# A change to a kernel

A Trainium2 kernel in raw Bass. Each change is traced through the code before it is run; then its result is given, and at the end why.

## The inputs

From the reference program:

~~~python
kernel_name = 'mk_adj_resnorm_d4_adj_r2_c87d3d'
~~~

The reference program's inputs, by name, type and shape:

~~~text
x: float32 [128, 64, 384]
adj: float32 [128, 64, 64]
L0_gnn_Wq: float32 [384, 384]
L0_gnn_Wk: float32 [384, 384]
L0_gnn_Wv: float32 [384, 384]
L0_gnn_bv: float32 [384]
L0_gnn_Wo: float32 [384, 384]
L0_gnn_bo: float32 [384]
L1_gnn_Wq: float32 [384, 384]
L1_gnn_bq: float32 [384]
L1_gnn_Wk: float32 [384, 384]
L1_gnn_bk: float32 [384]
L1_gnn_Wv: float32 [384, 384]
L1_gnn_bv: float32 [384]
L1_gnn_beta: float32 []
L2_gnn_Wl: float32 [2, 384, 384]
L2_gnn_bl: float32 [2, 384]
L2_gnn_Ws: float32 [2, 384, 384]
L2_gnn_bs: float32 [2, 384]
L2_gnn_Wr: float32 [2, 384, 384]
L2_gnn_br: float32 [2, 384]
L2_gnn_ln_w: float32 [2, 384]
L2_gnn_ln_b: float32 [2, 384]
L3_gnn_Wq: float32 [384, 384]
L3_gnn_Wk: float32 [384, 384]
L3_gnn_Wv: float32 [384, 384]
L3_gnn_bv: float32 [384]
L3_gnn_Wo: float32 [384, 384]
L3_gnn_bo: float32 [384]
~~~

## The kernel

This version passes the check below. Parts that the changes do not touch are left out, as marked.

~~~python
from contextlib import ExitStack
import concourse.bass as bass
from concourse import mybir
F32 = mybir.dt.float32
F32R = mybir.dt.float32r
ALU = mybir.AluOpType
ACT = mybir.ActivationFunctionType
AX = mybir.AxisListType
P = 128
NODES = 64
D = 384
KT = D // P
# ... lines 13 to 15 left out
UNITS = 4
# ... lines 17 to 22 left out
def counted(value):
    return not isinstance(value, int) or value > 0
def inside(index, count):
    return not isinstance(index, int) or 0 <= index < count
def over_groups(eng, groups, group):
    pairs = groups // 2
    for par in range(2):
        group(par, 0, par)
    with eng.Fori(1, pairs - 1) as pair:
        for par in range(2):
            group(pair * 2 + par, pair, par)
    for par in range(2):
        group(groups - 2 + par, pairs - 1, par)
class Shared:
    def __init__(self, nc, ctx, first_mats):
# ... lines 38 to 44 left out
        self.epst = sb("epst", [P, 1])
# ... lines 46 to 55 left out
        with nc.Block() as block:
# ... lines 57 to 60 left out
            def _(pool):
# ... lines 62 to 64 left out
                nc.gpsimd.memset(self.epst[:, :], LN_EPS).then_inc(c_const, 1)
                nc.gpsimd.memset(self.epsi[:, :], LN_EPS_INNER).then_inc(c_const, 1)
                pool.wait_ge(c_const, 5)
                nc.gpsimd.affine_select(out=self.ident[:, :], in_=self.ones[:, :], compare_op=ALU.is_equal, fill=0.0,
# ... lines 69 to 82 left out
    def load(self, sp, mats, free=None):
# ... lines 84 to 88 left out
class Pass:
# ... lines 90 to 93 left out
    def ps(self, name, shape):
# ... lines 95 to 98 left out
def attention_pass(nc, tag, src, dst, adj, weights, scale, transposed, wo, bv, bo, beta, edge_factor, groups,
                   shared, next_mats):
    units = groups * UNITS
# ... lines 102 to 105 left out
    src_u = src.rearrange("(i u p) d -> i u p d", u=UNITS, p=P)
    dst_u = dst.rearrange("(i u p) d -> i u p d", u=UNITS, p=P)
    with ExitStack() as ctx:
# ... lines 109 to 111 left out
        mhalf, epst = shared.mhalf, shared.epst
# ... lines 113 to 130 left out
        oT = [a.sb(f"oT{b}", [P, 2, KT, P], F32R) for b in range(2)] if wo else None
        scaled = None if wo else [a.sb(f"scaled{b}", [P, D]) for b in range(2)]
        xr = [a.sb(f"xr{b}", [P, D]) for b in range(2)]
# ... lines 134 to 136 left out
        ps_s = a.ps("ps_s", [P, 2 * 512])
        logits = ps_s[:, 8:8 + HEADS * HEAD_STEP].rearrange("p (h x) -> p h x", x=HEAD_STEP)
        ps_t = a.ps("ps_t", [P, 2 * 512])
        ps_o = a.ps("ps_o", [P, 512])
        ps_y = a.ps("ps_y", [P, 512])
        ps_p = [a.ps(f"ps_p{b}", [P, 512]) for b in range(2)]
# ... lines 143 to 148 left out
        s_xr = [a.sem(f"s_xr{b}") for b in range(2)]
# ... lines 150 to 156 left out
        dve_m0, dve_rinv, dve_res, dve_bn, dve_mv, dve_y = (
            a.sem(x) for x in ("dve_m0", "dve_rinv", "dve_res", "dve_bn", "dve_mv", "dve_y"))
        pool_sub, pool_p, pool_ve, pool_rs, pool_v, pool_xr, pool_res = (
            a.sem(x) for x in ("pool_sub", "pool_p", "pool_ve", "pool_rs", "pool_v", "pool_xr", "pool_res"))
# ... lines 161 to 165 left out
        def exists(i, pos):
            return inside(i + (2 if AHEAD[pos][0] == "x" else 1), groups)
# ... lines 168 to 178 left out
        def _(sp):
# ... lines 180 to 182 left out
                heads = bv.rearrange("(a h o d) -> a h o d", a=1, o=2, d=32)[:, :, odd, :]
                sp.dma_start(bvs[64 * odd:64 * odd + 64, :, 32 * odd:32 * odd + 32],
                             heads.to_broadcast([64, PAIRS, 32])).then_inc(s_small, 16)
            if bo is not None:
                sp.dma_start(bos[:, :], bo.rearrange("(a d) -> a d", a=1).to_broadcast([P, D])).then_inc(s_small, 16)
            for j, b in enumerate(row_bias_cols or ()):
                sp.dma_start(qkb[:, j, :], b.rearrange("(t p) -> p t", p=P),
                             allow_slow_non_contiguous=True).then_inc(s_small, 16)
            if beta is not None:
                sp.dma_start(betas[:, :], beta.to_broadcast([P, 1])).then_inc(s_small, 16)
            sp.dma_start(edge[0][:, :, :], adj_g[0]).then_inc(s_edge[0], 16)
# ... lines 194 to 199 stand in the diff
                    sp.dma_start(dst_u[i, s], yo[s % 2][:, :]).then_inc(s_out[s % 2], 16)
            def group(i, pair, par):
                for s in range(UNITS):
                    n = i * UNITS + s
                    if s == 0 and inside(i + 1, groups):
                        if counted((i - 1) * UNITS + UNITS):
                            sp.wait_ge(dve_sc, (i - 1) * UNITS + UNITS)
                        sp.dma_start(edge[1 - par][:, :, :], adj_g[i + 1]).then_inc(s_edge[1 - par], 16)
# ... lines 208 to 221 stand in the diff
                sp.wait_ge(s_out[b], 16 * (units // 2))
        @block.gpsimd
        def _(pool):
            def rstd(n, b):
                if inside(n, units):
                    pool.wait_ge(dve_mv, n + 1)
                    nc.gpsimd.tensor_tensor(ln[b][:, 8:9], ln[b][:, 7:8], epst[:, :], ALU.add).then_inc(pool_ve, 1)
                    pool.wait_ge(pool_ve, n + 1)
                    nc.gpsimd.tensor_tensor(ln[b][:, 9:10], ln[b][:, 8:9], mhalf[:, :], ALU.pow).then_inc(pool_rs, 1)
            def value_bias(n, par, s):
                pool.wait_ge(act_v, n + 1)
# ... lines 233 to 235 left out
            def output_bias(n, count, b):
                if not inside(n, units) or bo is None:
                    return
                pool.wait_ge(s_xr[b], 16 * (count + 1))
                nc.gpsimd.tensor_tensor(xr[b][:, :], xr[b][:, :], bos[:, :], ALU.add).then_inc(pool_xr, 1)
            def add_rows(n, count, b):
                if not inside(n, units):
                    return
                pool.wait_ge(s_xr[b], 16 * (count + 1))
                pool.wait_ge(dve_o, n + 1)
                if counted(n - 1):
                    pool.wait_ge(dve_y, n - 1)
                nc.gpsimd.tensor_tensor(res[b][:, :], scaled[b][:, :], xr[b][:, :], ALU.add).then_inc(pool_res, 1)
            pool.wait_ge(s_small, 16 * n_small)
# ... lines 250 to 256 stand in the diff
                    nc.gpsimd.tensor_tensor(pr[b][:, :, :], sc[b][:, :, :],
                                            st[b][:, 0, :].unsqueeze(2).to_broadcast([P, HEADS, NODES]),
# ... lines 259 to 276 stand in the diff
            if transposed:
                for m in range(NM):
                    pe.wait_ge(s_raw[m], loaded[m])
                    for t in range(KT):
                        step = m * KT + t
                        if counted(step - 3):
                            pe.wait_ge(dve_w, step - 3)
                        for o in range(KT):
                            last = nc.tensor.transpose(ps_w[step % 4][:, o * P:(o + 1) * P],
                                                       raw[m][:, o, t * P:(t + 1) * P], ident[:, :])
                        last.then_inc(pe_w, 1)
            def rows_T(g, t, bank):
                for u in range(UNITS):
                    last = nc.tensor.transpose(bank[:, u * P:(u + 1) * P], xa[:, u, t * P:(t + 1) * P], ident[:, :])
                last.then_inc(pe_x, 1)
            def ahead(i, par, pos):
# ... lines 293 to 299 left out
                elif kind == "v":
# ... lines 301 to 306 left out
                if kind == "x":
                    pe.wait_ge(s_xa, 16 * (i + 3))
                    rows_T(i + 2, o, bank)
# ... lines 310 to 312 left out
                rows = xT[1 - par]
                if kind == "v":
                    for c, (l, r) in enumerate(SPLIT):
                        for t in range(KT):
                            last = nc.tensor.matmul(bank[:, :D], rows[:, l, t, o * P:(o + 1) * P], W[2][:, r, t, :],
                                                    start=c + t == 0, stop=c == 2 and t == KT - 1)
                else:
                    m = "qk".index(kind)
                    for c, (l, r) in enumerate(SPLIT):
                        for t in range(KT):
                            last = nc.tensor.matmul(bank[:, :], W[m][:, l, t, o * P:(o + 1) * P], rows[:, r, t, :],
                                                    start=c + t == 0, stop=c == 2 and t == KT - 1)
                last.then_inc(pe_p, 1)
            def scores_may(n, i, s):
                if not inside(n, units):
# ... lines 328 to 342 left out
            def probs_T(n, b):
                if not inside(n, units):
                    return
                pe.wait_ge(pool_p if wo else act_e, n + 1)
                for h in range(PAIRS):
                    if h in (0, 4):
                        if counted(2 * n - 1 + (h == 4)):
                            pe.wait_ge(act_pT, 2 * n - 1 + (h == 4))
                    last = nc.tensor.transpose(ps_t[:, h * P:(h + 1) * P], pr[b][:, 2 * h:2 * h + 2, :], ident[:, :])
                    if h in (3, 5):
                        last.then_inc(pe_t, 1)
            def values(n, par, s):
                if not inside(n, units):
                    return
                pe.wait_ge(act_pT, 2 * (n + 1))
                pe.wait_ge(pool_v, n + 1)
                if wo:
                    if counted(n):
                        pe.wait_ge(act_o, n)
                if counted(n):
                    pe.wait_ge(dve_o, n)
                for t in range(KT):
                    for r in range(2):
                        for g in range(GPU):
                            if not wo:
                                h = 2 * t + r
                                last = nc.tensor.matmul(ps_o[g * NODES:(g + 1) * NODES, h * 64:(h + 1) * 64],
                                                        pT[s % 2][:, KT * r + t, g * NODES:(g + 1) * NODES],
                                                        v2[par][:, GPU * s + g, h, :], start=True, stop=True)
                                continue
                            last = nc.tensor.matmul(ps_o[64 * r:64 * r + 64, t * P + g * NODES:t * P + (g + 1) * NODES],
                                                    v2[par][:, GPU * s + g, 2 * t + r, :],
                                                    pT[s % 2][:, KT * r + t, g * NODES:(g + 1) * NODES],
                                                    start=True, stop=True)
                last.then_inc(pe_o, 1)
            def output(n, b):
                if not inside(n, units) or not wo:
                    return
                pe.wait_ge(act_o, n + 1)
                if counted(n):
                    pe.wait_ge(dve_res, n)
                pe.wait_ge(dve_o, n + 1)
                for c, (l, r) in enumerate(SPLIT):
                    for t in range(KT):
                        last = nc.tensor.matmul(ps_y[:, :D], oT[b][:, l, t, :], W[3][:, r, t, :],
                                                start=c + t == 0, stop=c == 2 and t == KT - 1)
                last.then_inc(pe_y, 1)
            pe.wait_ge(s_xa, 16)
            pe.wait_ge(dve_w, steps)
            for t in range(KT):
                if t == 2:
                    pe.wait_ge(dve_x, 1)
                rows_T(0, t, bank_of(1, t - 3))
            for pos in range(len(AHEAD)):
                ahead(-1, 1, pos)
            def fill(i, par, s, c):
                for pos in BETWEEN[s][c]:
                    ahead(i, par, pos)
# ... lines 401 to 424 stand in the diff
        def _(act):
            for step in range(steps):
                m, t = divmod(step, KT)
                if transposed:
                    act.wait_ge(pe_w, step + 1)
                    nc.scalar.activation(W[m][:, 0, t, :], ps_w[step % 4][:, :D], ACT.Copy).then_inc(act_w, 1)
                else:
                    act.wait_ge(s_raw[m], loaded[m])
                    nc.scalar.activation(W[m][:, 0, t, :], raw[m][:, t, :], ACT.Copy).then_inc(act_w, 1)
            if row_bias_cols:
                act.wait_ge(s_small, 16 * n_small)
                act.wait_ge(dve_kb, 2)
            def rows_T(g, gpar, t, bank):
                act.wait_ge(pe_x, KT * g + t + 1)
                nc.scalar.activation(xT[gpar][:, 0, t, :], bank[:, :], ACT.Copy).then_inc(act_x, 1)
            def taken(g, gpar, idx, bank):
                act.wait_ge(pe_p, 10 * g + idx + 1)
                if idx < 6:
                    m, o = divmod(idx, 3)
                    if inside(g - 2, groups):
# ... lines 445 to 470 left out
            def ahead(i, par, pos):
                if exists(i, pos):
                    kind, o = AHEAD[pos]
                    if kind == "x":
                        rows_T(i + 2, par, o, bank_of(par, pos))
                    else:
                        taken(i + 1, 1 - par, {"q": 0, "k": 3, "v": 6}[kind] + o, bank_of(par, pos))
            def fill(i, par, s, c):
                for pos in BETWEEN[s][c]:
                    ahead(i, par, pos)
            for t in range(KT):
                rows_T(0, 0, t, bank_of(1, t - 3))
            for pos in range(len(AHEAD)):
                ahead(-1, 1, pos)
            def probs_T(n, b):
                if not inside(n, units):
                    return
                for half, (lo, hi) in enumerate(((0, 4), (4, 6))):
                    act.wait_ge(pe_t, 2 * n + half + 1)
                    if counted(n - 1):
                        act.wait_ge(pe_o, n - 1)
                    nc.scalar.activation(pT[b][:, lo:hi, :], ps_t[:, lo * P:hi * P].rearrange("p (h q) -> p h q", q=P),
                                         ACT.Copy).then_inc(act_pT, 1)
            def exp(n, b):
                act.wait_ge(pool_sub, n + 1)
                nc.scalar.activation(pr[b][:, :, :], pr[b][:, :, :], ACT.Exp).then_inc(act_e, 1)
            def values(n, b):
                if not inside(n, units) or not wo:
                    return
                act.wait_ge(pe_o, n + 1)
                if counted(n - 1):
                    act.wait_ge(pe_y, n - 1)
                if counted(n - 1):
                    act.wait_ge(dve_o, n - 1)
                nc.scalar.activation(oT[b][:, 0, :, :], ps_o[:, :D].rearrange("p (t q) -> p t q", q=P),
                                     ACT.Copy).then_inc(act_o, 1)
# ... lines 507 to 528 stand in the diff
        def _(dve):
            nc.vector.memset(bvs[:, :, :], 0.0).then_inc(c_zero, 1)
            for step in range(steps):
                m, t = divmod(step, KT)
                dve.wait_ge(act_w, step + 1)
                got = ps_w[step % 4][:, :D] if transposed else raw[m][:, t, :]
                nc.vector.tensor_tensor(W[m][:, 1, t, :], got, W[m][:, 0, t, :].bitcast(F32),
                                        ALU.subtract).then_inc(dve_w, 1)
            def rows_T(g, gpar, t, bank):
                dve.wait_ge(act_x, KT * g + t + 1)
                nc.vector.tensor_tensor(xT[gpar][:, 1, t, :], bank[:, :], xT[gpar][:, 0, t, :].bitcast(F32),
                                        ALU.subtract).then_inc(dve_x, 1)
            def fill(i, par, s):
                for chunk in BETWEEN[s]:
                    for pos in chunk:
                        kind, t = AHEAD[pos]
                        if kind == "x" and exists(i, pos):
                            rows_T(i + 2, par, t, bank_of(par, pos))
            def edges(g, pair, gpar):
                if not inside(g, groups):
                    return
                dve.wait_ge(s_edge[gpar], 16 * (pair + 1))
# ... lines 551 to 558 left out
            def softmax_max(n, par, s):
# ... lines 560 to 569 left out
                if counted(n - 1):
                    dve.wait_ge(pool_p if wo else pool_sub, n - 1)
                nc.vector.tensor_reduce(st[b][:, 0, :], sc[b][:, :, :], AX.X, ALU.max).then_inc(dve_mx, 1)
                if wo:
                    nc.vector.tensor_reduce(st[b][:, 1, :], sc[b][:, :, :], AX.X, ALU.min).then_inc(dve_mn, 1)
            def softmax_sum(n, s):
# ... lines 576 to 578 left out
                if wo:
# ... lines 580 to 593 left out
            def low_part(n, b):
                if not inside(n, units):
                    return
                if not wo:
                    dve.wait_ge(pe_o, n + 1)
                    dve.wait_ge(dve_rinv, n + 1)
                    if counted(n - 1):
                        dve.wait_ge(pool_res, n - 1)
                    heads = scaled[b][:, :].rearrange("p (h d) -> p h d", h=HEADS)
                    rinv = st[b][:, 5, :].unsqueeze(2).to_broadcast([P, HEADS, D // HEADS])
                    nc.vector.tensor_tensor(heads, ps_o[:, :D].rearrange("p (h d) -> p h d", h=HEADS), rinv,
                                            ALU.mult).then_inc(dve_o, 1)
                    return
                dve.wait_ge(act_o, n + 1)
                nc.vector.tensor_tensor(oT[b][:, 1, :, :], ps_o[:, :D].rearrange("p (t q) -> p t q", q=P),
                                        oT[b][:, 0, :, :].bitcast(F32), ALU.subtract).then_inc(dve_o, 1)
            def residual(n, count, b):
                if not inside(n, units):
                    return
                if wo:
                    dve.wait_ge(pe_y, n + 1)
                    dve.wait_ge(pool_xr, n + 1)
                    nc.vector.tensor_tensor(res[b][:, :], ps_y[:, :D], xr[b][:, :], ALU.add).then_inc(dve_res, 1)
                    dve.wait_ge(dve_res, n + 1)
                else:
                    dve.wait_ge(pool_res, n + 1)
                nc.vector.bn_stats(ln[b][:, 0:6], res[b][:, :]).then_inc(dve_bn, 1)
                dve.wait_ge(s_small, 16)
                dve.wait_ge(dve_bn, n + 1)
                nc.vector.bn_aggr(ln[b][:, 6:8], ln[b][:, 0:6]).then_inc(dve_mv, 1)
            def normed(n, count, b):
                if not inside(n, units):
                    return
                dve.wait_ge(pool_rs, n + 1)
                dve.wait_ge(dve_mv, n + 1)
                if counted(16 * count):
                    dve.wait_ge(s_out[b], 16 * count)
                nc.vector.tensor_scalar(yo[b][:, :], res[b][:, :], ln[b][:, 6:7], ln[b][:, 9:10], ALU.subtract,
                                        ALU.mult).then_inc(dve_y, 1)
# ... lines 633 to 635 left out
                for j in range(2):
                    nc.vector.tensor_scalar(kbm[:, j, :], qkb[:, 1, :], even_odd[:, j:j + 1], 0.0, ALU.mult, ALU.add).then_inc(dve_kb, 1)
            for t in range(KT):
                rows_T(0, 0, t, bank_of(1, t - 3))
            edges(0, 0, 0)
            fill(-1, 1, 0)
            fill(-1, 1, 1)
            fill(-1, 1, 2)
            fill(-1, 1, 3)
            ni = [0]
            def group(i, pair, par):
# ... lines 647 to 664 stand in the diff
    nc.all_engine_barrier()
def digcn_pass(nc, tag, src, dst, adj, mats, row_biases, ln_scale, ln_shift, residual_src, groups, shared,
               next_mats):
    units = groups * UNITS
    LEFT, RIGHT, SELF = range(3)
    src_g = src.rearrange("(i u p) d -> i p u d", u=UNITS, p=P)
    adj_g = adj.rearrange("(i u p) k -> i p u k", u=UNITS, p=P)
    dst_u = dst.rearrange("(i u p) d -> i u p d", u=UNITS, p=P)
    ends = residual_src is not None
    if ends:
        res_u = residual_src.rearrange("(i u p) d -> i u p d", u=UNITS, p=P)
    with ExitStack() as ctx:
# ... lines 677 to 679 left out
        mhalf, minus, epst, epsi = shared.mhalf, shared.minus, shared.epst, shared.epsi
# ... lines 681 to 687 left out
        after = a.sb("after", [P, P])
        before = a.sb("before", [P, P])
# ... lines 690 to 710 left out
        xr = [a.sb(f"xr{b}", [P, D]) for b in range(2)]
        c3 = [a.sb(f"c3{b}", [P, D]) for b in range(2)]
        yo = [a.sb(f"yo{b}", [P, D]) for b in range(2)]
        ps_h = [a.ps(f"ps_h{m}", [P, 512]) for m in range(3)]
        ps_c = a.ps("ps_c", [P, 512])
        ps_u = a.ps("ps_u", [P, 512])
        ps_a = a.ps("ps_a", [P, 512])
        ps_x = [a.ps(f"ps_x{b}", [P, 512]) for b in range(2)]
# ... lines 719 to 721 left out
        s_xr = [a.sem(f"s_xr{b}") for b in range(2)]
# ... lines 723 to 731 left out
        dve_c, dve_bn, dve_mv, dve_g, dve_o, dve_r, dve_bn2, dve_mv2 = (
            a.sem(x) for x in ("dve_c", "dve_bn", "dve_mv", "dve_g", "dve_o", "dve_r", "dve_bn2", "dve_mv2"))
        pool_x, pool_h, pool_d, pool_pick, pool_a, pool_ve, pool_rs, pool_ve2, pool_rs2 = (
            a.sem(x) for x in ("pool_x", "pool_h", "pool_d", "pool_pick", "pool_a", "pool_ve", "pool_rs", "pool_ve2", "pool_rs2"))
# ... lines 736 to 742 left out
        @block.sync
        def _(sp):
            sp.dma_start(xa[:, :, :], src_g[0]).then_inc(s_xa, 16)
            sp.dma_start(edge[0][:, :, :], adj_g[0]).then_inc(s_edge[0], 16)
            for row in (0, 32):
                sp.dma_start(brow[row:row + 1, :], row_biases[SELF]).then_inc(s_small, 16)
            for m in (LEFT, RIGHT):
                sp.dma_start(sides[:, m, :], row_biases[m].to_broadcast([P, D])).then_inc(s_small, 16)
            sp.dma_start(gain[:, :], ln_scale.to_broadcast([P, D])).then_inc(s_small, 16)
            sp.dma_start(shift[:, :], ln_shift.to_broadcast([P, D])).then_inc(s_small, 16)
# ... lines 753 to 758 stand in the diff
                    sp.dma_start(dst_u[i, s], yo[s % 2][:, :]).then_inc(s_out[s % 2], 16)
            def group(i, pair, par):
                for s in range(UNITS):
                    n = i * UNITS + s
                    if s == 1 and inside(i + 1, groups):
                        if counted(i):
                            sp.wait_ge(pool_d, i)
                        sp.dma_start(edge[1 - par][:, :, :], adj_g[i + 1]).then_inc(s_edge[1 - par], 16)
                    if s == 1 and inside(i + 2, groups):
# ... lines 768 to 781 stand in the diff
                sp.wait_ge(s_out[b], 16 * (units // 2))
        @block.gpsimd
        def _(pool):
            nc.gpsimd.affine_select(out=after[:, :], in_=ones[:, :], compare_op=ALU.is_gt, fill=0.0,
                                    base=0, pattern=[[-1, P]], channel_multiplier=1).then_inc(c_mask, 1)
            nc.gpsimd.affine_select(out=before[:, :], in_=ones[:, :], compare_op=ALU.is_gt, fill=0.0,
                                    base=0, pattern=[[1, P]], channel_multiplier=-1).then_inc(c_mask, 1)
            nc.gpsimd.tensor_tensor(same[:, :], ident[:, 0:NODES], ident[:, NODES:P], ALU.add).then_inc(c_mask, 1)
            def attention(g, gpar, step):
                if not inside(g, groups):
# ... lines 792 to 798 left out
                elif step == 2:
# ... lines 800 to 813 left out
            def rstd(n, b, eps, at, ready, ve, rs):
                if inside(n, units):
                    pool.wait_ge(ready, n + 1)
                    if ends:
                        nc.gpsimd.tensor_tensor(ln[b][:, at + 4:at + 5], ln[b][:, at:at + 1], minus[:, :], ALU.mult).then_inc(ve, 1)
                    nc.gpsimd.tensor_tensor(ln[b][:, at + 2:at + 3], ln[b][:, at + 1:at + 2], eps[:, :], ALU.add).then_inc(ve, 1)
                    pool.wait_ge(ve, (n + 1) * (2 if ends else 1))
                    nc.gpsimd.tensor_tensor(ln[b][:, at + 3:at + 4], ln[b][:, at + 2:at + 3], mhalf[:, :], ALU.pow).then_inc(rs, 1)
                    if ends:
                        pool.wait_ge(rs, 2 * n + 1)
                        nc.gpsimd.tensor_tensor(ln[b][:, at + 4:at + 5], ln[b][:, at + 4:at + 5], ln[b][:, at + 3:at + 4],
                                                ALU.mult).then_inc(rs, 1)
            def rows_low(g, gpar, tiles=range(KT)):
                if not inside(g, groups):
                    return
                for t in tiles:
                    pool.wait_ge(act_x, KT * g + t + 1)
                    nc.gpsimd.tensor_tensor(hT[gpar][:, 1, t, :], hF[gpar][:, t, :], hT[gpar][:, 0, t, :].bitcast(F32),
                                            ALU.subtract).then_inc(pool_x, 1)
            def left_right(n, b, m):
                pool.wait_ge(act_h, 3 * n + m + 1)
                nc.gpsimd.tensor_tensor(hp[b][:, m, 1, :], hf[b][:, m, :], hp[b][:, m, 0, :].bitcast(F32),
                                        ALU.subtract).then_inc(pool_h, 1)
            rows_low(0, 0)
            for step in range(1, 4):
                attention(0, 0, step)
            def group(i, pair, par):
                pi[0] = pair
# ... lines 842 to 858 stand in the diff
        def _(pe):
            for m in range(3):
                pe.wait_ge(s_raw[m], loaded[m])
                for t in range(KT):
                    step = m * KT + t
                    if counted(step - 3):
                        pe.wait_ge(dve_w, step - 3)
                    for o in range(KT):
                        last = nc.tensor.transpose(ps_w[step % 4][:, o * P:(o + 1) * P],
                                                   raw[m][:, o, t * P:(t + 1) * P], ident[:, :])
                    last.then_inc(pe_w, 1)
            def rows_T(g, gpar, tiles=range(KT)):
                if not inside(g, groups):
                    return
                pe.wait_ge(s_xa, 16 * (g + 1))
                for t in tiles:
                    if counted(KT * g + t - 1):
                        pe.wait_ge(act_x, KT * g + t - 1)
                    for u in range(UNITS):
                        last = nc.tensor.transpose(ps_x[(gpar + t) % 2][:, u * P:(u + 1) * P],
                                                   xa[:, u, t * P:(t + 1) * P], ident[:, :])
                    last.then_inc(pe_x, 1)
            def products(g, gpar):
                if not inside(g, groups):
# ... lines 883 to 893 left out
            def attention_T(g):
                if not inside(g, groups):
# ... lines 896 to 919 left out
            def context(n, gpar, s):
                if not inside(n, units):
# ... lines 922 to 935 left out
            rows_T(0, 0)
            products(0, 0)
            pe.wait_ge(c_zero, zeros)
            attention_T(0)
            pe.wait_ge(c_row, rows_ready)
            def group(i, pair, par):
                for s in range(UNITS):
                    n = i * UNITS + s
                    if s:
                        ppar, ps, ga[0] = par, s - 1, 2 * (i + 1)
# ... lines 946 to 953 stand in the diff
                        attention_T(i + 1)
                    if s == 0:
                        rows_T(i + 1, 1 - par, (1,))
# ... lines 957 to 962 stand in the diff
        @block.scalar
        def _(act):
            for step in range(steps):
                m, t = divmod(step, KT)
                act.wait_ge(pe_w, step + 1)
                nc.scalar.activation(W[m][:, 0, t, :], ps_w[step % 4][:, :D], ACT.Copy).then_inc(act_w, 1)
            act.wait_ge(s_small, 16 * n_small)
            act.wait_ge(c_zero, zeros)
            nc.scalar.activation(bias[0:1, :], brow[0:1, :], ACT.Copy).then_inc(c_row, 1)
            nc.scalar.activation(bround[32:33, :], brow[32:33, :], ACT.Copy).then_inc(act_w, 1)
            def rows_T(g, gpar, tiles=range(KT)):
                if not inside(g, groups):
                    return
                for t in tiles:
                    act.wait_ge(pe_x, KT * g + t + 1)
                    bank = ps_x[(gpar + t) % 2]
                    nc.scalar.activation(hF[gpar][:, t, :], bank[:, :], ACT.Copy).then_inc(act_f, 1)
                    nc.scalar.activation(hT[gpar][:, 0, t, :], bank[:, :], ACT.Copy).then_inc(act_x, 1)
            def attention(g, gpar, step):
                if not inside(g, groups):
# ... lines 983 to 997 left out
            def relu(n, count, b):
                if inside(n, units) and not ends:
                    act.wait_ge(dve_o, n + 1)
                    if counted(16 * count):
                        act.wait_ge(s_out[b], 16 * count)
                    nc.scalar.activation(yo[b][:, :], c2[b][:, :], ACT.Relu).then_inc(act_y, 1)
            def standardise(n, b):
                if inside(n, units) and ends:
# ... lines 1006 to 1010 left out
            def normed(n, count, b):
                if inside(n, units) and ends:
                    act.wait_ge(pool_rs2, 2 * (n + 1))
                    if counted(16 * count):
                        act.wait_ge(s_out[b], 16 * count)
                    nc.scalar.activation(yo[b][:, :], c3[b][:, :], ACT.Identity, bias=ln[b][:, 21:22],
                                         scale=ln[b][:, 20:21]).then_inc(act_y, 1)
            rows_T(0, 0)
            for step in range(1, 3):
                attention(0, 0, step)
            def group(i, pair, par):
# ... lines 1022 to 1032 stand in the diff
                    standardise(n - 1, 1 - b)
                    relu(n - 2, pair * 4 + 2 * par + s // 2 - 1, b)
                    act.wait_ge(pe_h, 3 * n + 3)
                    act.wait_ge(dve_dg, i + 1)
# ... lines 1037 to 1049 stand in the diff
            nc.vector.memset(wide[:, :, :], 0.0).then_inc(c_zero, 1)
            for step in range(steps):
                m, t = divmod(step, KT)
                dve.wait_ge(act_w, step + 1)
                nc.vector.tensor_tensor(W[m][:, 1, t, :], ps_w[step % 4][:, :D], W[m][:, 0, t, :].bitcast(F32),
                                        ALU.subtract).then_inc(dve_w, 1)
            dve.wait_ge(act_w, steps + 1)
            dve.wait_ge(s_small, 16 * n_small)
            nc.vector.tensor_tensor(bias[32:33, :], brow[32:33, :], bround[32:33, :].bitcast(F32),
                                    ALU.subtract).then_inc(c_row, 1)
            dve.wait_ge(c_mask, masks)
            def attention(g, gpar, step):
                if not inside(g, groups):
# ... lines 1063 to 1071 left out
                elif step == 1:
                    dve.wait_ge(act_e, g + 1)
                    nc.vector.tensor_reduce(st[:, 1, :], u2[:, :, :], AX.X, ALU.add).then_inc(dve_sum, 1)
                elif step == 2:
# ... lines 1076 to 1092 left out
                elif step == 3:
# ... lines 1094 to 1109 left out
            def context(n, b):
                if not inside(n, units):
# ... lines 1112 to 1114 left out
                if ends:
# ... lines 1116 to 1123 left out
            def inner_norm(n, count, b):
                if not inside(n, units):
                    return
                if ends:
# ... lines 1128 to 1132 left out
                    dve.wait_ge(s_xr[b], 16 * (count + 1))
                    if counted(n - 1):
                        dve.wait_ge(act_y, n - 1)
                    nc.vector.scalar_tensor_tensor(out=c3[b][:, :], in0=c2[b][:, :], scalar=0.0, in1=xr[b][:, :],
                                                   op0=ALU.max, op1=ALU.add).then_inc(dve_r, 1)
                    dve.wait_ge(dve_r, n + 1)
# ... lines 1139 to 1141 left out
                    nc.vector.bn_aggr(ln[b][:, 17:19], ln[b][:, 11:17]).then_inc(dve_mv2, 1)
# ... lines 1143 to 1152 left out
            for step in range(5):
                attention(0, 0, step)
            def group(i, pair, par):
                for s in range(UNITS):
                    n, b = i * UNITS + s, s % 2
                    left_right(n, b, LEFT)
                    context(n - 1, 1 - b)
                    if s == 2:
                        attention(i + 1, 1 - par, 1)
                    left_right(n, b, RIGHT)
# ... lines 1163 to 1175 stand in the diff
def graph_layers(nc, ins, out):
    def flat(name):
        return ins[name].rearrange("b n d -> (b n) d")
    x, adj = flat("x"), flat("adj")
    groups = x.shape[0] // ROWS
    kept = [nc.dram_tensor(f"rows{k}", (x.shape[0], D), F32, kind="Internal").ap() for k in range(4)]
    y = out.rearrange("b n d -> (b n) d")
    l0, l1, l2, l3 = (lambda k, layer=layer: ins[f"L{layer}_gnn_{k}"] for layer in range(4))
    w0 = [l0(k) for k in ("Wq", "Wk", "Wv", "Wo")]
    w1 = [l1(k) for k in ("Wq", "Wk", "Wv")]
    w2 = [[l2(m)[k] for m in ("Wl", "Wr", "Ws")] for k in range(2)]
# ... lines 1187 to 1220 left out
~~~

## The check

Each version is built for the chip and then run in the instruction-level simulator with its race detector on. The run must end, and the outputs must be finite and agree with the reference within bounds. A version can fail by a data race, a semaphore race, a deadlock, NaN or inf, wrong values, a read of memory that it has not written, or a refusal by the build. The simulator fills memory that was never written with NaN and refuses most reads of bytes that still belong to an earlier tile.

## Change 1, to the kernel above

~~~diff
--- before.py
+++ after.py
@@ -194,6 +194,11 @@
             sp.wait_ge(pe_x, KT)
             sp.dma_start(xa[:, :, :], src_g[1]).then_inc(s_xa, 16)
             shared.load(sp, next_mats, lambda m: sp.wait_ge(dve_w, KT * min(m + 1, NM)))
+            def rows(n, i, s):
+                if inside(n, units):
+                    if counted(n - 1):
+                        sp.wait_ge(dve_res if wo else pool_res, n - 1)
+                    sp.dma_start(xr[s % 2][:, :], src_u[i, s]).then_inc(s_xr[s % 2], 16)
             def store(n, i, s):
                 if inside(n, units):
                     sp.wait_ge(dve_y, n + 1)
@@ -208,14 +213,11 @@
                     if s == 0 and inside(i + 2, groups):
                         sp.wait_ge(pe_x, KT * (i + 2))
                         sp.dma_start(xa[:, :, :], src_g[i + 2]).then_inc(s_xa, 16)
-                    if counted(n - 1):
-                        sp.wait_ge(dve_res if wo else pool_res, n - 1)
-                    sp.dma_start(xr[s % 2][:, :], src_u[i, s]).then_inc(s_xr[s % 2], 16)
-                    if s >= 2:
-                        store(n - 2, i, s - 2)
-                    else:
-                        store(n - 2, i - 1, s + 2)
+                    rows(n - 1, *((i, s - 1) if s else (i - 1, UNITS - 1)))
+                    store(n - 3, *((i, s - 3) if s == 3 else (i - 1, s + 1)))
             over_groups(sp, groups, group)
+            rows(units - 1, groups - 1, 3)
+            store(units - 3, groups - 1, 1)
             store(units - 2, groups - 1, 2)
             store(units - 1, groups - 1, 3)
             for b in range(2):
@@ -250,7 +252,7 @@
             def group(i, pair, par):
                 for s in range(UNITS):
                     n, b = i * UNITS + s, s % 2
-                    rstd(n - 2, b)
+                    rstd(n - 3, 1 - b)
                     pool.wait_ge(dve_mx, n + 1)
                     if counted(2 * (n - 1)):
                         pool.wait_ge(pe_t, 2 * (n - 1))
@@ -259,18 +261,20 @@
                                             ALU.subtract).then_inc(pool_sub, 1)
                     value_bias(n, par, s)
                     if not wo:
-                        add_rows(n - 1, pair * 4 + 2 * par + (s - 1) // 2, (s - 1) % 2)
+                        add_rows(n - 2, pair * 4 + 2 * par + s // 2 - 1, b)
                         continue
-                    output_bias(n - 1, pair * 4 + 2 * par + (s - 1) // 2, (s - 1) % 2)
+                    output_bias(n - 2, pair * 4 + 2 * par + s // 2 - 1, b)
                     pool.wait_ge(dve_rinv, n + 1)
                     nc.gpsimd.tensor_tensor(pr[b][:, :, :], pr[b][:, :, :],
                                             st[b][:, 5, :].unsqueeze(2).to_broadcast([P, HEADS, NODES]),
                                             ALU.mult).then_inc(pool_p, 1)
             over_groups(pool, groups, group)
-            output_bias(units - 1, units // 2 - 1, 1)
-            if not wo:
-                add_rows(units - 1, units // 2 - 1, 1)
-            rstd(units - 2, 0)
+            for n in (units - 2, units - 1):
+                if wo:
+                    output_bias(n, n // 2, n % 2)
+                else:
+                    add_rows(n, n // 2, n % 2)
+                rstd(n - 1, 1 - n % 2)
             rstd(units - 1, 1)
         @block.tensor
         def _(pe):
@@ -401,24 +405,23 @@
             def group(i, pair, par):
                 for s in range(UNITS):
                     n = i * UNITS + s
-                    ppar, ps = (par, s - 1) if s else (1 - par, UNITS - 1)
+                    ppar, ps = (par, s - 2) if s >= 2 else (1 - par, s + 2)
                     scores(n, par, s)
+                    values(n - 2, ppar, ps)
                     fill(i, par, s, 0)
-                    probs_T(n - 1, ps % 2)
+                    probs_T(n - 1, 1 - s % 2)
                     fill(i, par, s, 1)
-                    values(n - 1, ppar, ps)
-                    if wo:
-                        fill(i, par, s, 2)
                     if s < UNITS - 1:
                         scores_may(n + 1, i, s + 1)
                     else:
                         scores_may(n + 1, i + 1, 0)
-                    if not wo:
-                        fill(i, par, s, 2)
-                    output(n - 1, ps % 2)
+                    output(n - 2, ps % 2)
+                    fill(i, par, s, 2)
             scores_may(0, 0, 0)
             over_groups(pe, groups, group)
+            values(units - 2, 1, UNITS - 2)
             probs_T(units - 1, 1)
+            output(units - 2, 0)
             values(units - 1, 1, UNITS - 1)
             output(units - 1, 1)
         @block.scalar
@@ -507,22 +510,18 @@
             def group(i, pair, par):
                 for s in range(UNITS):
                     n = i * UNITS + s
+                    values(n - 2, s % 2)
                     fill(i, par, s, 0)
                     probs_T(n - 1, (s - 1) % 2)
                     if s < 2:
                         fill(i, par, s, 1)
-                        values(n - 1, (s - 1) % 2)
                         exp(n, s % 2)
-                    elif s == 2:
-                        exp(n, s % 2)
-                        fill(i, par, s, 1)
-                        values(n - 1, (s - 1) % 2)
                     else:
                         exp(n, s % 2)
-                        values(n - 1, (s - 1) % 2)
                         fill(i, par, s, 1)
                     fill(i, par, s, 2)
             over_groups(act, groups, group)
+            values(units - 2, 0)
             probs_T(units - 1, 1)
             values(units - 1, 1)
         @block.vector
@@ -647,18 +646,20 @@
                 ni[0] = i
                 for s in range(UNITS):
                     n = i * UNITS + s
-                    count = pair * 4 + 2 * par + s // 2 - 1
-                    residual(n - 2, count, s % 2)
+                    count = pair * 4 + 2 * par + (s - 3) // 2
+                    residual(n - 3, count, 1 - s % 2)
                     softmax_max(n, par, s)
-                    normed(n - 2, count, s % 2)
+                    low_part(n - 2, s % 2)
+                    normed(n - 3, count, 1 - s % 2)
                     if s == 2:
                         edges(i + 1, pair + (1 if par else 0), 1 - par)
-                    low_part(n - 1, (s - 1) % 2)
                     softmax_sum(n, s)
                     fill(i, par, s)
             over_groups(dve, groups, group)
-            low_part(units - 1, 1)
-            for n in (units - 2, units - 1):
+            low_part(units - 2, 0)
+            for n in (units - 3, units - 2, units - 1):
+                if n == units - 2:
+                    low_part(n + 1, 1)
                 residual(n, n // 2, n % 2)
                 normed(n, n // 2, n % 2)
     nc.clear_and_free_semaphores(a.sems)
@@ -753,6 +754,11 @@
             sp.wait_ge(pe_x, KT)
             sp.dma_start(xa[:, :, :], src_g[1]).then_inc(s_xa, 16)
             shared.load(sp, next_mats, lambda m: sp.wait_ge(dve_w, KT * min(m + 1, 3)))
+            def rows(n, i, s):
+                if inside(n, units):
+                    if counted(n - 1):
+                        sp.wait_ge(dve_r, n - 1)
+                    sp.dma_start(xr[s % 2][:, :], res_u[i, s]).then_inc(s_xr[s % 2], 16)
             def store(n, i, s):
                 if inside(n, units):
                     sp.wait_ge(act_y, n + 1)
@@ -768,14 +774,12 @@
                         sp.wait_ge(pe_x, KT * (i + 2))
                         sp.dma_start(xa[:, :, :], src_g[i + 2]).then_inc(s_xa, 16)
                     if ends:
-                        if counted(n - 1):
-                            sp.wait_ge(dve_r, n - 1)
-                        sp.dma_start(xr[s % 2][:, :], res_u[i, s]).then_inc(s_xr[s % 2], 16)
-                    if s >= 2:
-                        store(n - 2, i, s - 2)
-                    else:
-                        store(n - 2, i - 1, s + 2)
+                        rows(n - 1, *((i, s - 1) if s else (i - 1, UNITS - 1)))
+                    store(n - 3, *((i, s - 3) if s == 3 else (i - 1, s + 1)))
             over_groups(sp, groups, group)
+            if ends:
+                rows(units - 1, groups - 1, 3)
+            store(units - 3, groups - 1, 1)
             store(units - 2, groups - 1, 2)
             store(units - 1, groups - 1, 3)
             for b in range(2):
@@ -842,17 +846,20 @@
                 for s in range(UNITS):
                     n = i * UNITS + s
                     if ends:
-                        rstd(n - 2, s % 2, epst, 17, dve_mv2, pool_ve2, pool_rs2)
+                        rstd(n - 3, 1 - s % 2, epst, 17, dve_mv2, pool_ve2, pool_rs2)
                     left_right(n, s % 2, LEFT)
+                    if s == 0:
+                        rows_low(i + 1, 1 - par, (0,))
                     rstd(n - 1, (s - 1) % 2, epsi, 6, dve_mv, pool_ve, pool_rs)
                     left_right(n, s % 2, RIGHT)
                     if s < 2:
-                        rows_low(i + 1, 1 - par, ((0, 1), (2,))[s])
+                        rows_low(i + 1, 1 - par, (s + 1,))
                     for step in ((), (), (1, 2), (3,))[s]:
                         attention(i + 1, 1 - par, step)
             over_groups(pool, groups, group)
             rstd(units - 1, 1, epsi, 6, dve_mv, pool_ve, pool_rs)
             if ends:
+                rstd(units - 3, 1, epst, 17, dve_mv2, pool_ve2, pool_rs2)
                 rstd(units - 2, 0, epst, 17, dve_mv2, pool_ve2, pool_rs2)
                 rstd(units - 1, 1, epst, 17, dve_mv2, pool_ve2, pool_rs2)
         @block.tensor
@@ -946,8 +953,8 @@
                     else:
                         ppar, ps, ga[0] = 1 - par, UNITS - 1, 2 * i
                     project(n, i, par, s, LEFT)
-                    if s < 2:
-                        rows_T(i + 1, 1 - par, (2 * s,))
+                    if s == 0:
+                        rows_T(i + 1, 1 - par, (0,))
                     context(n - 1, ppar, ps)
                     project(n, i, par, s, RIGHT)
                     if s == 3:
@@ -957,6 +964,8 @@
                     if s == 1:
                         products(i + 1, 1 - par)
                     project(n, i, par, s, SELF)
+                    if s == 0:
+                        rows_T(i + 1, 1 - par, (2,))
             over_groups(pe, groups, group)
             ga[0] = 2 * groups
             context(units - 1, 1, UNITS - 1)
@@ -1022,11 +1031,11 @@
                 for s in range(UNITS):
                     n, b = i * UNITS + s, s % 2
                     left_right(n, b, LEFT)
-                    if s < 2:
-                        rows_T(i + 1, 1 - par, (2 * s,))
+                    if s == 0:
+                        rows_T(i + 1, 1 - par, (0,))
                     if s == 2:
                         attention(i + 1, 1 - par, 1)
-                    normed(n - 2, pair * 4 + 2 * par + s // 2 - 1, b)
+                    normed(n - 3, pair * 4 + 2 * par + (s - 3) // 2, 1 - b)
                     left_right(n, b, RIGHT)
                     if s == 0:
                         rows_T(i + 1, 1 - par, (1,))
@@ -1037,13 +1046,16 @@
                     if counted(n - 1):
                         act.wait_ge(dve_c, n - 1)
                     nc.scalar.activation(hs[b][:, :], ps_h[SELF][:, :D], ACT.Copy, scale=diag[par][:, s:s + 1]).then_inc(act_h, 1)
+                    if s == 0:
+                        rows_T(i + 1, 1 - par, (2,))
                     if s == 3:
                         attention(i + 1, 1 - par, 2)
             over_groups(act, groups, group)
             standardise(units - 1, 1)
             for n in (units - 2, units - 1):
                 relu(n, units // 2 - 1, n % 2)
-                normed(n, units // 2 - 1, n % 2)
+            for n in (units - 3, units - 2, units - 1):
+                normed(n, n // 2, n % 2)
         @block.vector
         def _(dve):
             nc.vector.memset(bias[:, :].bitcast(F32), 0.0).then_inc(c_zero, 1)
@@ -1163,13 +1175,18 @@
                     if s == 3:
                         attention(i + 1, 1 - par, 3)
                         attention(i + 1, 1 - par, 4)
-                    inner_norm(n - 1, pair * 4 + 2 * par + (s + 1) // 2 - 1, 1 - b)
+                    if ends:
+                        inner_norm(n - 2, pair * 4 + 2 * par + s // 2 - 1, b)
+                    else:
+                        inner_norm(n - 1, pair * 4 + 2 * par + (s + 1) // 2 - 1, 1 - b)
                     if s == 1:
                         attention(i + 1, 1 - par, 0)
                     if s == 2:
                         attention(i + 1, 1 - par, 2)
             over_groups(dve, groups, group)
             context(units - 1, 1)
+            if ends:
+                inner_norm(units - 2, units // 2 - 1, 0)
             inner_norm(units - 1, units // 2 - 1, 1)
     nc.clear_and_free_semaphores(a.sems)
     nc.all_engine_barrier()
~~~

### Trace

1. Hunks in order.
   - Attention `sp`: new `rows` helper (`xr`, `s_xr`); in `group`, `rows(n - 1)` and `store(n - 3)` (`yo`, `s_out`), with tail calls.
   - Attention `pool`: `rstd(n - 3)`, and `add_rows`/`output_bias(n - 2)`; new tail (`ln`, `res`, `xr`).
   - Attention `pe`: `values(n - 2)` directly after `scores`, `output(n - 2)`, `fill` chunk 2 last (`ps_o`, `ps_y`, `pT`, `v2`, `oT`).
   - Attention `act`: `values(n - 2)` first; `exp` before chunk 1 for s >= 2.
   - Attention `dve`: `residual`/`normed(n - 3)`, and `low_part(n - 2)` before `softmax_sum(n)` (`st`, `scaled`, `res`, `ln`, `yo`).
   - Digcn `sp`: the same shift. `pool`: `rstd(n - 3)` at column 17, `rows_low` split 0,1 | 2. `pe` and `act`: `rows_T` tile 2 moves from s=1 to the end of s=0 (`ps_x`, `hF`, `hT`). `act`: `normed(n - 3)`. `dve`: `inner_norm(n - 2)` if `ends`.

2. Attention `rows`. At n=4i, s=0, the call is `rows(4i-1, i-1, 3)`: slot `xr[1]`, and 4i-1 is odd. At s=1 it is `(i, 0)`, slot 0. For i=0, s=0, `inside(-1, units)` is false. The guard `sp.wait_ge(dve_res if wo else pool_res, n - 1)` in the helper's own n means unit n-2, the last user of that slot, has been read. For unit 2 the wait is 1, so unit 0 is finished. That user had waited for the full `s_xr`, so two DMAs never count on one semaphore together. The tail issues `rows(units - 1)` once. Every unit gets one load.

3. `store(n - 3)`. s=0 gives (i-1, 1), s=1 gives (i-1, 2), s=2 gives (i-1, 3), s=3 gives (i, 0); each equals unit 4i+s-3. The tail stores units-3, -2, -1 with s 1, 2, 3, so `s_out[b]` reaches `16 * (units // 2)`. Counts on `dve`: unit n-3 has index (8*pair+4*par+s-3)//2 = 4*pair+2*par+(s-3)//2, as written, with slot `1 - s % 2`. On `pool`, unit n-2 has 4*pair+2*par+s//2-1 and slot `b`. These agree.

4. `ps_o`, `pT` and `v2`. Is `values(n - 2)` reading slots still held? s=0 gives ppar=1-par, ps=2, `pT[0]`; s=2 gives par, ps=0. `pe.wait_ge(act_pT, 2 * (n + 1))` with unit n-2 asks for 2(n-1), produced by `act` at step n-1. The overwrite of `pT` by `probs_T(n-1)` waits `pe_o >= n-2`, that is, unit n-3 has been used. `ps_o` is released by `act_o` and `dve_o` at n-2, both covering unit n-3. The `v2` release wait in `taken` is left out. `values(4i-1)` now runs at s=1 of group i, later than before; no printed line places a value product ahead of it, so nothing can be found from that.

5. `oT` and `ps_y`. `act` `values(n-2)` waits `pe_y >= n-3` (unit n-4, same slot, read). `low_part` follows `act_o`. `output(n-2)` waits `dve_res >= n-2`, so unit n-3 has left `ps_y`. `act` and `dve` reads of `ps_o` are serialised by `act_o`, and PE returns only after `dve_o`; the bank-collision rule of the Trainium skill's PSUM page is kept.

6. `st` row 5 without `wo`. `low_part(n-2)` reads `st[b][:, 5, :]`, and unit n shares that slot. Does unit n overwrite it first? `softmax_max` writes row 0 (row 1 only if `wo`) in the printed lines; `low_part` stands before `softmax_sum(n)`, which produces the next `dve_rinv`. The VectorE queue is strict FIFO per the TensorE page, and this is a read followed by a write. The order of the two calls, with the `dve_sum` wait in `softmax_sum` before the write, closes it. With `wo`, row 5 is read by `pool`, and `softmax_max` still waits `pool_p`.

7. `res`, `scaled` and `ln`. `add_rows(n-2)` writes `res[b]`; `dve_y >= n-3` means `normed(n-4)` is done. `scaled[b]` for unit n-2 waits `pool_res >= n-3`, so unit n-4 was added. `rstd(n-3)` follows `dve_mv >= n-2`, and `normed(n-5)` is earlier on `dve`. The spacing is still two.

8. Cycle at a middle step n? PE runs `scores(n)`, then `values(n-2)` from step n-1 results. `act` copies the high part. `dve` does `residual(n-3)` (`pe_y` n-2 came at PE step n-1; `pool_res` n-2 at pool step n-1), `softmax_max(n)`, `low_part(n-2)`, then `normed(n-3)`, whose `pool_rs` comes from the first line of pool step n and needs only this step's `dve_mv`. `softmax_sum` follows `exp(n)`, and pool reaches `pool_sub` after `dve_mx`. `output(n-2)` needs only results before `softmax_sum`. Chunk 2 after `scores_may` was already the order without `wo`. Chunk 1 for s >= 2 comes after `exp`, which releases `dve` sooner. `ahead`'s bank waits are left out, but PE no longer has to pass chunk 1 before `low_part` can run. No cycle.

9. Attention tail. Pool: add units-2, `rstd(units-3)`, add units-1, `rstd(units-2)`, `rstd(units-1)`. DVE: `low_part(units-2)`, residual and normed for units-3, then `low_part(units-1)`, and so on. `add_rows(units-2)` needs `dve_o` units-1, given first. `add_rows(units-1)` needs `dve_o` units and `dve_y` units-2, both reachable after `rstd(units-3)`. `normed(units-2)` follows. PE `output(units-2)` needs residual units-3, and `values(units-1)` then follows. It ends.

10. Digcn `rows_T` tile 2. Its bank is `(gpar + 2) % 2`, tile 0's bank. PE waits `act_x >= KT*g+1`, which tile 0's copy supplies after `left_right(LEFT)` on `act`. PE order is LEFT, tile 0, context, RIGHT, tile 1, SELF, tile 2; `act` follows the same order. Is `hT[1 - par]` still read by group i-1? Its last `project`, unit 4i-1, precedes these transposes on PE, and `act` waits `pe_x`; the TensorE page says matmuls start and complete in program order. `xa` for i+2 waits `pe_x` at KT*(i+2), now met earlier.

11. `rows_low`. Tile 0 waits `act_x` before `rstd(n-1)`; `act` supplies it before `standardise(n-1)`. Tile 1 follows RIGHT, and `act` copies it before `standardise`. Tile 2 comes at s=1 after RIGHT, whose PE work precedes `products(i + 1)`. All three `pool_x` steps keep their order.

12. `inner_norm(n-2)`. `c3[b]` waits `act_y >= n-3`, so `normed(n-4)` is done. Could `standardise` reuse `c1` too early? Its own waits are left out, but `rstd(n)` needs the `dve_mv` of `context(n)` at step n+1, behind `inner_norm(n-2)` at step n on the same queue. `context(n-1)` at step n likewise comes after `inner_norm(n-3)`. `ln` columns 19 to 21: `rstd(n-3)` follows `dve_mv2`, which follows `act_y` for `normed(n-5)`. `normed(n-3)` takes `pool_rs2` from the start of pool step n. The semaphores rise monotonically.

13. Digcn tail. `rstd` units-3 uses `inner_norm(units-3)` from the last trip. `inner_norm(units-2)` needs `normed(units-4)`, done at the last trip. `inner_norm(units-1)` needs `normed(units-3)`, which `act` reaches after `standardise(units-1)`, fed by pool's first tail `rstd`. `rows(units-1)` waits `dve_r >= units-2`, met. Without `ends`, `relu(units-1)` waits for `store(units-3)`, which depends on `relu(units-3)` in the loop. It ends.

14. Weighing. No new buffer or operand appears; this is one extra unit of lag with slots, counts and tails shifted consistently. The riskiest accesses are `st` row 5, closed by `low_part(n - 2, s % 2)` standing before `softmax_sum(n, s)` and its `dve_sum` wait, and `v2`, whose release wait is unseen. The forecast is a pass.

Verdict before the run: it passes the check (chance of passing: 84 in 100).

### Result

The version passed the check. It also gave the right result on a Trainium2 chip.

## Why change 1 passed

A near version deadlocked:

~~~text
DeadlockException: Deadlock detected!
simulate(): machine quiescent with 5 timeline(s) still parked — deadlock:
  Core 0: PL waits for DVE, DVE waits for PL.
  The program has branches, so an instruction said to be still to come may never run.
  Core 0: PL is stuck at I-5236 (EventSemaphore, just before kernel.py:250): l1_dve_o (Sem141) is 63 and must be >= 64. DVE I-8492 (TensorTensor, kernel.py:603) would add 1, but comes 3 instructions after I-8487, where DVE is stuck.
[cut]
~~~

From that version to this one:

~~~diff
--- before.py
+++ after.py
@@ -659,6 +659,6 @@
             low_part(units - 2, 0)
             for n in (units - 3, units - 2, units - 1):
-                if n == units - 1:
-                    low_part(n, 1)
+                if n == units - 2:
+                    low_part(n + 1, 1)
                 residual(n, n // 2, n % 2)
                 normed(n, n // 2, n % 2)
~~~

The riskiest place is the attention drain without `wo`. There `pool` and `dve` feed each other through `dve_o`, `dve_y` and `pool_rs`, and each queue runs in the order written.

After `rstd(units-3)`, `pool` runs `add_rows(units - 1)`, which needs `dve_o` at `units`. Only then does it run `rstd(units - 2)`, which `normed(units - 2)` awaits through `pool_rs`. So `low_part(units - 1)` must precede that `normed`. `if n == units - 2:` with `low_part(n + 1, 1)` ensures it. Its own waits can be met: `pool_res` at units-2 comes from the last loop trip, and `pe_o` follows `low_part(units - 2, 0)`.

The near version called `low_part(n, 1)` at `n == units - 1`, after `normed(units - 2)`. With 64 units, `pool` held at `l1_dve_o` 63, needing 64. The adding TensorTensor, I-8492, stood three instructions after I-8487, where `dve` was stuck. That stop is likely the `pool_rs` wait of `normed(62)`, which the message does not name.

With `wo`, `low_part` is also not too early: `residual(units - 3)` has raised `dve_res` to units-2, so `output(units - 2)` and then `values(units - 1)` can go.

The rule, from the code and the message: an increment must not stand behind a wait that needs it.

The trace in hindsight. The forecast was right. Step 9 decided it: it walked both drains in order and put `low_part(units-1)` after the units-3 pair, before `normed(units-2)`. Recounted, its needs hold: `dve_o` at units, `dve_y` at units-2, `dve_res` at units-2 from `residual(units-3)`.



Step 14 named `st` row 5 and `v2` as riskiest and left out the drain, the place where the near version broke. Steps 4 (`v2` release), 6 (`dve_rinv` producer), 8 (`ahead` bank waits), 10 (`project` and `products`) and 12 (`standardise`) rest partly on left-out lines. The simulator pass settles those doubts for the simulator, and the chip's right result supports them for the runs made there.

To carry over. When a software pipeline gains a unit of lag, walk the drain after the loop on every pair of engines that wait on each other, and check that each increment stands before any wait whose release depends on it.
